# A change to a kernel

A Trainium2 kernel in Tile for eight cores. Each change is traced through the code before it is run; then its result is given, and at the end why.

## The inputs

From the reference program:

~~~python
kernel_name = 'mk_adj_ffn_d1_adj_r2_41131b'
~~~

The reference program's inputs, by name, type and shape, before any split over the cores:

~~~text
x: bfloat16 [1354, 256]
adj: bfloat16 [1354, 1354]
L0_gnn_W_sa: bfloat16 [256, 256]
L0_gnn_a_sa: bfloat16 [1, 512]
L0_gnn_W_gcnb: bfloat16 [256, 256]
L0_gnn_b_gcnb: bfloat16 [256]
L0_gnn_Wa: bfloat16 [1, 512]
L0_gnn_ba: bfloat16 [1]
L0_gnn_Wb: bfloat16 [1, 512]
L0_gnn_bb: bfloat16 [1]
L0_ffn_gate_w: bfloat16 [256, 16]
L0_ffn_routing_bias: bfloat16 [16]
L0_ffn_w1: bfloat16 [16, 256, 1365]
L0_ffn_w2: bfloat16 [16, 256, 1365]
L0_ffn_w3: bfloat16 [16, 1365, 256]
L0_ffn_sw1: bfloat16 [256, 1365]
L0_ffn_sw2: bfloat16 [256, 1365]
L0_ffn_sw3: bfloat16 [1365, 256]
~~~

## The kernel

This version passes the check below. Parts that the changes do not touch are left out, as marked.

~~~python
import concourse.bass as bass
from concourse import mybir
from concourse.masks import make_identity
BF = mybir.dt.bfloat16
F32 = mybir.dt.float32
ALU = mybir.AluOpType
ACT = mybir.ActivationFunctionType
AX = mybir.AxisListType
N, D, H, E = 1354, 256, 1365, 16
NT, LAST = 11, 74
OWN, HALF = 170, 85
HT = [128] * 10 + [85]
S, HS, NP, BIG, DUM = 256, 128, 5, 16384.0, 1360
TAB = DUM + S
FL = 340
PL = 256 + 16 + 4
U32, I32 = mybir.dt.uint32, mybir.dt.int32
ET = mybir.EngineType
def input_shard_spec():
    return {}
def kernel(tc, ins, outs):
    nc = tc.nc
    out = outs[0]
    x, adj = ins["x"], ins["adj"]
    with tc.sbuf_pool(name="const", bufs=1) as cp, \
         tc.sbuf_pool(name="work", bufs=2) as wp, \
         tc.sbuf_pool(name="wts", bufs=1) as wt:
        xa = cp.tile([128, NT, D], BF, name="xa")
        nc.sync.dma_start(out=xa[:, 0:4, :], in_=x[0:512, :].rearrange("(k p) d -> p k d", p=128))
        arow = cp.tile([4, 128], BF, name="arow")
# ... lines 31 to 35 left out
        xo = cp.tile([HALF, 2, D], BF, name="xo")
        nc.scalar.dma_start(out=xo[:], in_=x[bass.ds(start, OWN), :].rearrange("(h p) d -> p h d", p=HALF))
        wsa = cp.tile([128, 2, D], BF, name="wsa")
        nc.scalar.dma_start(out=wsa[:], in_=ins["L0_gnn_W_sa"].rearrange("(k p) d -> p k d", p=128))
        ao = cp.tile([HALF, 2, N], BF, name="ao")
        nc.scalar.dma_start(out=ao[:], in_=adj[bass.ds(start, OWN), :].rearrange("(h p) d -> p h d", p=HALF))
        prow = cp.tile([8, 128], BF, name="prow")
        for i, nm in enumerate(("L0_gnn_Wa", "L0_gnn_Wb")):
            nc.sync.dma_start(out=prow[4 * i:4 * i + 4, :], in_=ins[nm].rearrange("o (k p) -> (o k) p", p=128))
        wgc = cp.tile([128, 2, D], BF, name="wgc")
        nc.sync.dma_start(out=wgc[:], in_=ins["L0_gnn_W_gcnb"].rearrange("(k p) d -> p k d", p=128))
        bgc = cp.tile([HALF, D], BF, name="bgc")
        nc.sync.dma_start(out=bgc[:], in_=ins["L0_gnn_b_gcnb"].rearrange("(o d) -> o d", o=1).to_broadcast([HALF, D]))
        bab = cp.tile([HALF, 2], BF, name="bab")
        nc.sync.dma_start(out=bab[:, 0:1], in_=ins["L0_gnn_ba"].rearrange("(o d) -> o d", o=1).to_broadcast([HALF, 1]))
        nc.sync.dma_start(out=bab[:, 1:2], in_=ins["L0_gnn_bb"].rearrange("(o d) -> o d", o=1).to_broadcast([HALF, 1]))
        gw = cp.tile([128, 2, E], BF, name="gw")
        nc.sync.dma_start(out=gw[:], in_=ins["L0_ffn_gate_w"].rearrange("(k p) e -> p k e", p=128))
        rb = cp.tile([HALF, E], BF, name="rb")
        nc.sync.dma_start(out=rb[:], in_=ins["L0_ffn_routing_bias"].rearrange("(o d) -> o d", o=1).to_broadcast([HALF, E]))
        ident = cp.tile([128, 128], BF, name="ident")
        make_identity(nc, ident[:])
        ident32 = cp.tile([128, 128], F32, name="ident32")
        mhalf = cp.tile([128, 13], F32, name="mhalf")
        nc.vector.memset(mhalf[:], -0.5)
        ones = cp.tile([128, 128], BF, name="ones")
        nc.vector.memset(ones[:], 1.0)
        wz = cp.tile([128, 512], BF, name="wz")
        nc.vector.memset(wz[:], 0.0)
        st = cp.tile([128, 13, 6], F32, name="st")
        nc.vector.memset(st[:], 1.0)
        W = []
        for j in range(4):
            W.append((wt.tile([128, 2, H], BF, name=f"w1_{j}"), wt.tile([128, 2, H], BF, name=f"w2_{j}"), wt.tile([128, 11, D], BF, name=f"w3_{j}")))
        W += W[0:2]
        def load_expert(j, e, behind=None):
            w1, w2, w3 = W[j]
            if e is None:
                s1, s2_, s3 = ins["L0_ffn_sw1"], ins["L0_ffn_sw2"], ins["L0_ffn_sw3"]
            else:
                s1, s2_, s3 = (ins["L0_ffn_w%d" % i][bass.ds(e, 1)].rearrange("o a b -> (o a) b") for i in (1, 2, 3))
            ds = [nc.sync.dma_start(out=w1[:], in_=s1.rearrange("(k p) h -> p k h", p=128)),
# ... lines 78 to 80 left out
            if behind is not None:
                for d, b in zip(ds[:3], [behind] + ds):
                    tc.add_manual_dep(d.ins, b.ins.name, mybir.DependencyInfo(mybir.DependencyClass.Sync, mybir.DependencyReason.DATA), reason="rows first")
# ... lines 84 to 88 left out
        with gp as gp, man0:
            rows = [128] * 10 + [LAST]
            idle = gp.tile([128, 512], F32, name="idle")
            def warm(n):
                for _ in range(n):
                    nc.tensor.matmul(idle[:], lhsT=ones[:], rhs=wz[:], start=True, stop=True)
            rr = cp.tile([128, 13], F32, name="rr")
            nbs = cp.tile([128, 13], F32, name="nbs")
            def norm_a(st, rr, lo, hi, p=128):
                n = hi - lo
                dd = wp.tile([128, 13], F32, tag="ln_d")
                vv = wp.tile([128, 13], F32, tag="ln_v")
                nc.vector.tensor_tensor(out=dd[:p, :n], in0=st[:p, lo:hi, 1], in1=st[:p, lo:hi, 4], op=ALU.subtract)
                nc.vector.tensor_tensor(out=vv[:p, :n], in0=st[:p, lo:hi, 2], in1=st[:p, lo:hi, 5], op=ALU.add)
                nc.vector.scalar_tensor_tensor(out=dd[:p, :n], in0=dd[:p, :n], scalar=64.0, in1=dd[:p, :n], op0=ALU.mult, op1=ALU.mult)
                nc.vector.tensor_tensor(out=vv[:p, :n], in0=vv[:p, :n], in1=dd[:p, :n], op=ALU.add)
                nc.vector.tensor_scalar(out=vv[:p, :n], in0=vv[:p, :n], scalar1=1.0 / D, scalar2=1e-5, op0=ALU.mult, op1=ALU.add)
                nc.gpsimd.tensor_tensor(out=rr[:p, lo:hi], in0=vv[:p, :n], in1=mhalf[:p, :n], op=ALU.pow)
                nc.vector.tensor_tensor(out=sms[:p, lo:hi], in0=st[:p, lo:hi, 1], in1=st[:p, lo:hi, 4], op=ALU.add)
            sms = cp.tile([128, 13], F32, name="sms")
            def norm_b(st, rr, nbs, lo, hi, p=128):
                nc.vector.scalar_tensor_tensor(out=nbs[:p, lo:hi], in0=sms[:p, lo:hi], scalar=-0.5, in1=rr[:p, lo:hi], op0=ALU.mult, op1=ALU.mult)
            def normalize(eng, out, src, k, r, rr=rr, nbs=nbs):
                if eng is nc.scalar:
                    nc.scalar.activation(out=out, in_=src, func=ACT.Identity, scale=rr[:r, k:k + 1], bias=nbs[:r, k:k + 1])
                else:
                    eng.tensor_scalar(out=out, in0=src, scalar1=rr[:r, k:k + 1], scalar2=nbs[:r, k:k + 1], op0=ALU.mult, op1=ALU.add)
            xn = cp.tile([128, NT, D], BF, name="xn")
            xno = cp.tile([HALF, 2, D], BF, name="xno")
            pv = gp.tile([128, 512], F32, name="pv")
            nc.vector.memset(pv[:, 0:32], 0.0)
            psr = pv[:, 16:32]
            pm = pv[:HALF, 64:128]
            xT0 = cp.tile([128, 2 * NT, 128], BF, name="xT0")
            def flip_x(g):
                pt = gp.tile([128, 8, 128], BF, tag="tr", bufs=3)
                n = 8 if g < 2 else 6
                for i in range(n):
                    k, q = divmod(8 * g + i, 2)
                    nc.tensor.transpose(pt[:, i, :rows[k]], xa[:rows[k], k, q * 128:(q + 1) * 128], ident[:rows[k], :rows[k]])
                nf = n if g < 2 else 4
                nc.scalar.copy(out=xT0[:, 8 * g:8 * g + nf, :], in_=pt[:, :nf, :])
                if g == 2:
                    nc.scalar.copy(out=xT0[:, 20:22, :LAST], in_=pt[:, 4:6, :LAST])
            aT = cp.tile([128, NT, OWN], BF, name="aT")
            def flip_a(ks, copy):
                pt = gp.tile([128, 5, 2, 86], BF, tag="tr", bufs=3)
                n, r = len(ks), rows[ks[0]]
                for k in ks:
                    for h in range(2):
                        nc.tensor.transpose(pt[:r, k - ks[0], h, :HALF], ao[:, h, k * 128:k * 128 + r], ident[:HALF, :HALF])
                copy(out=aT[:r, ks[0]:ks[0] + n, :].rearrange("p k (h i) -> p k h i", h=2), in_=pt[:r, :n, :, :HALF])
            sr = cp.tile([128, NT], F32, name="sr")
            s99 = cp.tile([128, NT], F32, name="s99")
            s01 = cp.tile([128, NT], F32, name="s01")
            def s_right(lo, hi):
                nc.vector.tensor_tensor(out=sr[:, lo:hi], in0=psr[:, lo:hi], in1=rr[:, 2 + lo:2 + hi], op=ALU.mult)
                nc.vector.scalar_tensor_tensor(out=sr[:, lo:hi], in0=nbs[:, 2 + lo:2 + hi], scalar=vs[:], in1=sr[:, lo:hi], op0=ALU.mult, op1=ALU.add)
                nc.vector.tensor_scalar(out=s99[:, lo:hi], in0=sr[:, lo:hi], scalar1=0.99, scalar2=None, op0=ALU.mult)
                nc.vector.tensor_scalar(out=s01[:, lo:hi], in0=sr[:, lo:hi], scalar1=-0.01, scalar2=None, op0=ALU.mult)
            def xv(lo, hi):
                for k in range(lo, hi):
                    for q in range(2):
                        nc.tensor.matmul(psr[:rows[k], k:k + 1], lhsT=xT0[:, 2 * k + q, :rows[k]], rhs=vb[:, q, 1:2], start=(q == 0), stop=(q == 1))
            un = cp.tile([128, NT, OWN], F32, name="un")
            ex = cp.tile([128, NT, OWN], BF, name="ex")
            eT = cp.tile([128, NT, OWN], BF, name="eT")
            nz = cp.tile([128, NT, OWN], BF, name="nz")
            def score(lo, hi):
                for k in range(lo, hi):
                    r = rows[k]
                    nc.vector.tensor_scalar(out=un[:r, k, :], in0=l99[:r], scalar1=s99[:r, k:k + 1], scalar2=0.0, op0=ALU.add, op1=ALU.max)
                    nc.scalar.activation(out=ex[:r, k, :], in_=un[:r, k, :], func=ACT.Exp, scale=-1.0, bias=s01[:r, k:k + 1])
            def edges(lo, hi):
                nc.vector.tensor_scalar(out=nz[:rows[lo], lo:hi, :], in0=aT[:rows[lo], lo:hi, :], scalar1=0.0, scalar2=None, op0=ALU.not_equal)
            def mask(lo, hi):
                r = rows[lo]
                nc.vector.tensor_tensor(out=eT[:r, lo:hi, :], in0=nz[:r, lo:hi, :], in1=ex[:r, lo:hi, :], op=ALU.mult)
            pag = gp.tile([128, 2, OWN], F32, name="pag")
            peg = gp.tile([128, 2, OWN], F32, name="peg")
            def agg(dst, mat, q, order, fill=0):
                for n, k in enumerate(order):
                    nc.tensor.matmul(dst[:, q, :], lhsT=xn[:rows[k], k, q * 128:(q + 1) * 128], rhs=mat[:rows[k], k, :], start=(n == 0), stop=(n == NT - 1))
                    if n < 7:
                        warm(fill)
            onesm = cp.tile([HALF, 128], BF, name="onesm")
            nc.vector.memset(onesm[:], 1.0)
            um = cp.tile([HALF, 128], BF, name="um")
            nc.vector.memset(um[:], 1.0)
            valid = cp.tile([HALF, 16], BF, name="valid")
            nc.vector.memset(valid[:], 1.0)
            offs = cp.tile([128, NP], F32, name="offs")
            nc.vector.memset(offs[:, 0:2], BIG)
            one16 = cp.tile([128, E], F32, name="one16")
            nc.vector.memset(one16[:], 1.0)
            mine = cp.tile([HALF, 2, PL], BF, name="mine")
            nc.vector.memset(mine[:, :, D + E + 2:PL], 1.0)
            M = cp.tile([HALF, 17, E], BF, name="M")
            nc.vector.memset(M[:, 16, :], 0.0)
            ohs = cp.tile([128, NP, E], F32, name="ohs")
            gio = cp.tile([128, 8, 3], F32, name="gio")
            nc.gpsimd.iota(gio[:], pattern=[[1, 8], [8, 3]], base=0, channel_multiplier=0, allow_small_or_imprecise_dtypes=True)
            eoh = cp.tile([128, 2, E], F32, name="eoh")
            nc.gpsimd.iota(eoh[:], pattern=[[-1, 2], [1, E]], base=0, channel_multiplier=0, allow_small_or_imprecise_dtypes=True)
            auf = cp.tile([HALF, 2, 2], F32, name="auf")
            nc.gpsimd.iota(auf[:, :, 0], pattern=[[1, 2]], base=0, channel_multiplier=0, allow_small_or_imprecise_dtypes=True)
            nc.gpsimd.iota(auf[:, :, 1], pattern=[[0, 2]], base=0, channel_multiplier=1, allow_small_or_imprecise_dtypes=True)
            iof = cp.tile([128, S], F32, name="iof")
            nc.gpsimd.iota(iof[:], pattern=[[1, S]], base=0, channel_multiplier=0, allow_small_or_imprecise_dtypes=True)
            nc.gpsimd.affine_select(out=um[:], in_=um[:], pattern=[[1, 128]], compare_op=ALU.is_gt, fill=0.0, base=0, channel_multiplier=-1)
            vv = valid[:, 0:12].rearrange("p (r t) -> p r t", t=2)[:, :, 1]
            nc.gpsimd.affine_select(out=vv, in_=vv, pattern=[[0, 6]], compare_op=ALU.is_gt, fill=0.0, base=HALF - 1, channel_multiplier=-1)
            eio = cp.tile([128, E], F32, name="eio")
            nc.gpsimd.iota(eio[:], pattern=[[1, E]], base=0, channel_multiplier=0, allow_small_or_imprecise_dtypes=True)
            ndum = cp.tile([HS, 2], F32, name="ndum")
            nc.gpsimd.iota(ndum[:], pattern=[[-HS, 2]], base=-DUM, channel_multiplier=-1, allow_small_or_imprecise_dtypes=True)
            tab = nc.dram_tensor("tab", [TAB, PL], BF)
            acc = nc.dram_tensor("acc", [TAB, D], BF)
            zero = cp.tile([HALF, 4, PL], BF, name="zero")
            nc.gpsimd.memset(zero[:], 0.0)
            nc.vector.tensor_copy(out=ident32[:], in_=ident[:])
            g3 = cp.tile([128, 3], F32, name="g3")
            nc.vector.tensor_copy(out=g3[:], in_=gio[:, bass.ds(pid, 1), :].rearrange("p o j -> p (o j)"))
            c2 = cp.tile([128, 1], F32, name="c2")
# ... lines 213 to 215 left out
            iob = cp.tile([128, S], BF, name="iob")
            nc.vector.tensor_copy(out=iob[:], in_=iof[:])
            nc.vector.tensor_copy(out=mine[:, :, D + E:D + E + 2], in_=auf[:])
            def stats(lo, hi):
                for k in range(lo, hi):
                    nc.vector.bn_stats(out=st[:rows[k], 2 + k, :], in_=xa[:rows[k], k, :])
            warm(6)
            flip_x(0)
            stats(0, 4)
            for h in range(2):
                nc.vector.bn_stats(out=st[:HALF, h, :], in_=xo[:, h, :])
            norm_a(st, rr, 0, 2, HALF)
            cols = cp.tile([128, 3, 2, 2], BF, name="cols")
            pvb = gp.tile([128, 4], BF, tag="tr", bufs=3)
            nc.tensor.transpose(pvb[:], arow[:], ident[:4, :4])
            nc.scalar.copy(out=cols[:, 0].rearrange("p b c -> p (b c)"), in_=pvb[:])
            pw = gp.tile([128, 2, D], BF, tag="tr", bufs=3)
            for k in range(2):
                for q in range(2):
                    nc.tensor.transpose(pw[:, q, k * 128:(k + 1) * 128], wsa[:, k, q * 128:(q + 1) * 128], ident[:])
            wT = cp.tile([128, 2, D], BF, name="wT")
            nc.scalar.copy(out=wT[:], in_=pw[:])
            flip_x(1)
            flip_a(range(0, 5), nc.scalar.copy)
            stats(4, 6)
            norm_a(st, rr, 2, 8)
            for k in range(2):
                for q in range(2):
                    nc.tensor.matmul(pv[:, 2 * k:2 * k + 2], lhsT=wT[:, q, k * 128:(k + 1) * 128], rhs=cols[:, 0, :, q], start=(q == 0), stop=(q == 1))
            norm_b(st, rr, nbs, 0, 2, HALF)
            vb = cp.tile([128, 2, 2], BF, name="vb")
            nc.vector.tensor_copy(out=vb[:].rearrange("p k s -> p (k s)"), in_=pv[:, 0:4])
            for h in range(2):
                normalize(nc.vector, xno[:, h, :], xo[:, h, :], h, HALF)
            vlb = cp.tile([128, 2, 128], BF, name="vlb")
            nc.vector.tensor_copy(out=vlb[:], in_=vb[:, :, 0:1].to_broadcast([128, 2, 128]))
            flip_x(2)
            for k in range(2):
                nc.tensor.matmul(pv[:, 4:5], lhsT=ones[:], rhs=vb[:, k, 1:2], start=(k == 0), stop=(k == 1))
            xoT = cp.tile([128, 2, OWN], BF, name="xoT")
            pt = gp.tile([128, 2, 2, 86], BF, tag="tr", bufs=3)
            for k in range(2):
                for h in range(2):
                    nc.tensor.transpose(pt[:, k, h, :HALF], xno[:, h, k * 128:(k + 1) * 128], ident[:HALF, :HALF])
            nc.scalar.copy(out=xoT[:].rearrange("p k (h i) -> p k h i", h=2), in_=pt[:, :, :, :HALF])
            xv(0, NT)
            psl = gp.tile([128, OWN], F32, name="psl")
            for k in range(2):
                nc.tensor.matmul(psl[:], lhsT=vlb[:, k, :], rhs=xoT[:, k, :], start=(k == 0), stop=(k == 1))
            l99 = cp.tile([128, OWN], F32, name="l99")
            nc.scalar.activation(out=l99[:], in_=psl[:], func=ACT.Copy, scale=0.99)
            flip_a(range(5, 10), nc.scalar.copy)
            flip_a(range(10, 11), nc.scalar.copy)
            stats(6, 7)
            norm_b(st, rr, nbs, 2, 8)
            for k in range(0, 6):
                normalize(nc.gpsimd, xn[:, k, :], xa[:, k, :], 2 + k, 128)
            stats(7, 9)
            vs = cp.tile([128, 1], F32, name="vs")
            nc.vector.tensor_copy(out=vs[:], in_=pv[:, 4:5])
            s_right(0, 6)
            stats(9, NT)
            norm_a(st, rr, 8, 13)
            score(0, 3)
            edges(0, 5)
            score(3, 6)
            warm(4)
            for h in range(2):
                for k in range(2):
                    nc.tensor.matmul(pm[:, 12 + h:13 + h], lhsT=xoT[:, k, h * HALF:(h + 1) * HALF], rhs=vb[:, k, 0:1], start=(k == 0), stop=(k == 1))
            for k in range(2):
                nc.tensor.matmul(pv[:, 32:48], lhsT=ones[:], rhs=gw[:, k, :], start=(k == 0), stop=(k == 1))
            pvb = gp.tile([128, 8], BF, tag="tr", bufs=3)
            nc.tensor.transpose(pvb[:], prow[:], ident[:8, :8])
            nc.scalar.copy(out=cols[:, 1:3].rearrange("p a b c -> p (a b c)"), in_=pvb[:])
            norm_b(st, rr, nbs, 8, 13)
            s_right(6, NT)
            score(6, 8)
            mask(0, 5)
            score(8, NT)
            for k in range(6, NT):
                normalize(nc.gpsimd, xn[:rows[k], k, :], xa[:rows[k], k, :], 2 + k, rows[k])
            edges(5, 10)
            edges(10, 11)
            mask(5, 8)
            mask(8, 10)
            mask(10, 11)
            order = range(NT)
            agg(pag, aT, 0, order, 1)
            agg(pag, aT, 1, order)
            for q in range(4):
                nc.sync.dma_start(out=acc[q * 340:q * 340 + 340, :].rearrange("(s p) d -> p s d", p=HALF), in_=zero[:, :, 0:D])
            nc.sync.dma_start(out=acc[DUM:TAB, :].rearrange("(p k) d -> p k d", k=4), in_=zero[:64, 0:4, 0:D])
            nc.sync.dma_start(out=tab[DUM:TAB, :].rearrange("(p k) d -> p k d", k=4), in_=zero[:64, 0:4, :])
            gT = cp.tile([128, 2, OWN], BF, name="gT")
            nc.scalar.copy(out=gT[:], in_=pag[:])
            for h in range(2):
                hs = slice(h * HALF, (h + 1) * HALF)
                for k in range(4):
                    nc.tensor.matmul(pm[:, 2 * h:2 * h + 2], lhsT=(gT[:, k, hs] if k < 2 else xoT[:, k - 2, hs]), rhs=cols[:, 1:3].rearrange("p a b c -> p a (b c)")[:, :, k], start=(k == 0), stop=(k == 3))
            pb = gp.tile([HALF, 2, D], F32, tag="tr", bufs=3)
            for h in range(2):
                for k in range(2):
                    nc.tensor.matmul(pb[:, h, :], lhsT=gT[:, k, h * HALF:(h + 1) * HALF], rhs=wgc[:, k, :], start=(k == 0), stop=False)
                nc.tensor.matmul(pb[:, h, :], lhsT=ones[0:1, 0:HALF], rhs=bgc[0:1, :], start=False, stop=True)
            for h in range(2):
                for k in range(NT):
                    nc.tensor.matmul(pm[:, 8 + h:9 + h], lhsT=eT[:rows[k], k, h * HALF:(h + 1) * HALF], rhs=ones[:rows[k], 0:1], start=(k == 0), stop=(k == NT - 1))
            order = range(NT)
            agg(peg, eT, 0, order)
            g = cp.tile([HALF, 2, 2], F32, name="g")
            den = cp.tile([HALF, 2], F32, name="den")
            eps = cp.tile([HALF, 2], F32, name="eps")
            nc.scalar.activation(out=eps[:], in_=pm[:, 12:14], func=ACT.Exp, scale=0.01)
            nc.vector.tensor_tensor(out=g[:], in0=pm[:, 0:4].rearrange("p (h c) -> p h c", c=2), in1=bab[:].unsqueeze(1).to_broadcast([HALF, 2, 2]), op=ALU.add)
            nc.scalar.activation(out=g[:], in_=g[:], func=ACT.Tanh, scale=0.5)
            hT0 = cp.tile([128, 2, OWN], BF, name="hT0")
            nc.vector.tensor_copy(out=hT0[:, 0, :], in_=peg[:, 0, :])
            agg(peg, eT, 1, order)
            nc.vector.tensor_scalar(out=g[:], in0=g[:], scalar1=0.5, scalar2=0.5, op0=ALU.mult, op1=ALU.add)
            nc.vector.scalar_tensor_tensor(out=den[:], in0=eps[:], scalar=1e-5, in1=pm[:, 8:10], op0=ALU.mult, op1=ALU.add)
            nc.vector.reciprocal(out=den[:], in_=den[:])
            nc.vector.tensor_tensor(out=den[:], in0=den[:], in1=g[:, :, 0], op=ALU.mult)
            nc.vector.tensor_copy(out=hT0[:, 1, :], in_=peg[:, 1, :])
            zb = cp.tile([HALF, 2, D], F32, name="zb")
            for h in range(2):
                nc.scalar.activation(out=zb[:, h, :], in_=pb[:, h, :], func=ACT.Copy, scale=g[:, h, 1:2])
            pa = [gp.tile([HALF, D], F32, tag="tr", bufs=3, name="pa") for _ in range(2)]
            for k in range(2):
                for h in range(2):
                    nc.tensor.matmul(pa[h][:], lhsT=hT0[:, k, h * HALF:(h + 1) * HALF], rhs=wsa[:, k, :], start=(k == 0), stop=(k == 1))
            gw32 = cp.tile([128, 2, E], F32, name="gw32")
            nc.vector.scalar_tensor_tensor(out=gw32[:], in0=pv[:, 32:48].unsqueeze(1).to_broadcast([128, 2, E]), scalar=-1.0 / D, in1=gw[:], op0=ALU.mult, op1=ALU.add)
            x5 = cp.tile([HALF, 2, D], F32, name="x5")
            y = cp.tile([HALF, 2, D], F32, name="y")
            st2 = cp.tile([HALF, 2, 6], F32, name="st2")
            mv = cp.tile([HALF, 2, 2], F32, name="mv")
            rr2 = cp.tile([HALF, 2], F32, name="rr2")
            nbs2 = cp.tile([HALF, 2], F32, name="nbs2")
            yT = cp.tile([128, 2, OWN], F32, name="yT")
# ... lines 356 to 360 left out
            for h in range(2):
                hs = slice(h * HALF, (h + 1) * HALF)
                nc.vector.scalar_tensor_tensor(out=y[:, h, :], in0=zb[:, h, :], scalar=0.5, in1=x5[:, h, :], op0=ALU.mult, op1=ALU.add)
                nc.vector.bn_stats(out=st2[:, h, :], in_=y[:, h, :])
                pt = gp.tile([128, 2, HALF], F32, tag="tr", bufs=3)
                for k in range(2):
                    nc.tensor.transpose(pt[:, k, :], y[:, h, k * 128:(k + 1) * 128], ident32[:HALF, :HALF])
                nc.scalar.copy(out=yT[:, :, hs], in_=pt[:])
            for h in range(2):
                nc.vector.bn_aggr(out=mv[:, h, :], in_=st2[:, h, :])
            nc.vector.tensor_scalar(out=rr2[:], in0=mv[:, :, 1], scalar1=1e-5, scalar2=None, op0=ALU.add)
            nc.gpsimd.tensor_tensor(out=rr2[:], in0=rr2[:], in1=mhalf[:HALF, 0:2], op=ALU.pow)
            for h in range(2):
                hs = slice(h * HALF, (h + 1) * HALF)
                for k in range(2):
                    nc.tensor.matmul(pm[:, 16 + E * h:16 + E * (h + 1)], lhsT=yT[:, k, hs], rhs=gw32[:, k, :], start=(k == 0), stop=(k == 1))
            warm(5)
            lg = cp.tile([HALF, 2, E], F32, name="lg")
            exg = cp.tile([HALF, 2, E], F32, name="exg")
            m8 = cp.tile([HALF, 2, 8], F32, name="m8")
            nc.vector.scalar_tensor_tensor(out=nbs2[:], in0=mv[:, :, 0], scalar=-1.0, in1=rr2[:], op0=ALU.mult, op1=ALU.mult)
            for h in range(2):
                nc.vector.scalar_tensor_tensor(out=lg[:, h, :], in0=pm[:, 16 + E * h:16 + E * (h + 1)], scalar=rr2[:, h:h + 1], in1=rb[:], op0=ALU.mult, op1=ALU.add)
            normalize(nc.scalar, mine[:, 0, 0:D], y[:, 0, :], 0, HALF, rr2, nbs2)
            for h in range(2):
# ... lines 386 to 389 left out
            sm = cp.tile([HALF, 2], F32, name="sm")
# ... lines 391 to 394 left out
            xT = cp.tile([128, 2, OWN], BF, name="xT")
            for h in range(2):
                pt = gp.tile([128, 2, 86], BF, tag="tr", bufs=3)
                for k in range(2):
                    nc.tensor.transpose(pt[:, k, :HALF], mine[:, h, k * 128:(k + 1) * 128], ident[:HALF, :HALF])
                nc.vector.tensor_copy(out=xT[:, :, h * HALF:(h + 1) * HALF], in_=pt[:, :, :HALF])
            warm(2)
        pp = tc.psum_pool(name="ps", bufs=2)
        man = tc.manual_schedule(engines={ET.PE, ET.DVE, ET.Activation, ET.Pool})
        with pp as pp, man:
            every = cp.tile([HALF, 8, 2, PL], BF, name="every")
# ... lines 406 to 410 left out
            nc.sync.dma_start(out=tab[0:DUM, :].rearrange("(s p) d -> p s d", p=HALF), in_=ev)
            def steps(gen, n=100):
                for _ in range(n):
                    if next(gen, True):
                        break
            def weave(*gens):
                gens = list(gens)
                while gens:
                    for g in list(gens):
                        if next(g, True):
                            gens.remove(g)
                        yield
            def ffn_a(j, xt, n, fill=iter(()), per=0, hooks={}):
                w1, w2, w3 = W[j]
                hT = wp.tile([128, 11, S], BF, tag="hT")
                for t0 in range(0, 11, 2):
                    ts = list(range(t0, min(t0 + 2, 11)))
                    m, nt = HT[t0], len(ts)
                    pa = pp.tile([128, 2, S], F32, tag="a")
                    pb = pp.tile([128, 2, S], F32, tag="b")
                    for ps, wx in ((pa, w1), (pb, w2)):
                        for t in ts:
                            for k in range(2):
                                nc.tensor.matmul(ps[:m, t - t0, :n], lhsT=wx[:, k, t * 128:t * 128 + m], rhs=xt[:, k, :], start=(k == 0), stop=(k == 1))
                    sg = wp.tile([128, 2, S], F32, tag="sg", bufs=2)
                    nc.scalar.activation(out=sg[:m, :nt, :n], in_=pa[:m, :nt, :n], func=ACT.Silu)
                    nc.vector.tensor_tensor(out=hT[:m, t0:t0 + nt, :n], in0=sg[:m, :nt, :n], in1=pb[:m, :nt, :n], op=ALU.mult)
                    steps(fill, per)
                    hooks.get(t0 // 2, int)()
                return hT
            def ffn_b(j, hT, n, h):
                w3 = W[j][2]
                r = n // 2
                po = pp.tile([128, D], F32, tag="o")
                for t in range(11):
                    m = HT[t]
                    nc.tensor.matmul(po[:r], lhsT=hT[:m, t, h * r:(h + 1) * r], rhs=w3[:m, t, :], start=(t == 0), stop=(t == 10))
                return po
            def pick(j, eng):
                zs = wp.tile([HALF, 16, E], F32, tag="zs")
                eng.tensor_tensor(out=zs[:], in0=Z[:], in1=ohs[:HALF, j:j + 1, :].to_broadcast([HALF, 16, E]), op=ALU.mult)
                return zs
            yb = cp.tile([HALF, 2, D], BF, name="yb")
            prk = pp.tile([128, 17, E], F32, tag="tr")
            Z = cp.tile([HALF, 16, E], F32, name="Z")
            tot = cp.tile([128, E], F32, name="tot")
            def chosen():
                nc.vector.scalar_tensor_tensor(out=M[:, 0:16, :], in0=ev[:, :, D:D + E], scalar=0.0, in1=valid[:].unsqueeze(2).to_broadcast([HALF, 16, E]), op0=ALU.is_gt, op1=ALU.mult)
            def ranks():
                nc.tensor.matmul(prk[:].rearrange("p s e -> p (s e)"), lhsT=um[:], rhs=M[:].rearrange("p s e -> p (s e)"), start=True, stop=False)
                for s in range(16):
                    nc.tensor.matmul(prk[:, s + 1:17, :], lhsT=onesm[:], rhs=M[:, s:s + 1, :].to_broadcast([HALF, 16 - s, E]), start=False, stop=(s == 15))
            def picks():
                nc.vector.scalar_tensor_tensor(out=Z[:], in0=prk[:HALF, 0:16, :], scalar=-BIG, in1=M[:, 0:16, :], op0=ALU.add, op1=ALU.mult)
                nc.scalar.copy(out=tot[:], in_=prk[:, 16, :])
                zs.extend((pick(0, nc.vector), pick(1, nc.gpsimd)))
            zs = []
            hTs = ffn_a(0, xT, OWN, hooks={3: chosen, 4: lambda: (ranks(), picks())})
            eji = cp.tile([128, 4], I32, name="eji")
            def blocks():
                nb = cp.tile([128, E], F32, name="nb")
# ... lines 472 to 477 left out
                incl = cp.tile([128, E], F32, name="incl")
                nc.vector.tensor_tensor_scan(out=incl[:], data0=one16[:], data1=nb[:], initial=0.0, op0=ALU.mult, op1=ALU.add)
                yield
                excl = cp.tile([128, E], F32, name="excl")
# ... lines 482 to 484 left out
                lo = cp.tile([128, 3, E], F32, name="lo")
# ... lines 486 to 492 left out
                ej = cp.tile([128, 4], F32, name="ej")
# ... lines 494 to 501 left out
                b0 = cp.tile([128, 3], F32, name="b0")
# ... lines 503 to 511 left out
            def act_onehot(out, nq):
                n = out.shape[-1]
                sq = wp.tile([HALF, S], F32, tag="sq")
                nc.scalar.activation(out=sq[:, :n], in_=iob[:HALF, 0:n], func=ACT.Square, bias=nq)
                nc.scalar.activation(out=out, in_=sq[:, :n], func=ACT.Relu, scale=-1.0, bias=one16[:HALF, 0:1])
            def rows(j, zs):
                q = wp.tile([HALF, 16], F32, tag="q")
                nc.vector.reduce_sum(out=q[:], in_=zs[:], axis=AX.X)
                yield
                nc.vector.tensor_scalar(out=q[:], in0=q[:], scalar1=offs[:HALF, j:j + 1], scalar2=None, op0=ALU.add)
                pos[j]["q"] = q
                yield
            def index(j, pr, c, fetch):
                dm = wp.tile([HS, 2], F32, tag="dm")
                nc.vector.scalar_tensor_tensor(out=dm[:], in0=pr[:, :, c + 2], scalar=-1.0, in1=ndum[:], op0=ALU.add, op1=ALU.mult)
                yield
                rid = wp.tile([HS, 2], F32, tag="rid")
                nc.vector.scalar_tensor_tensor(out=rid[:], in0=pr[:, :, c], scalar=float(HALF), in1=dm[:], op0=ALU.mult, op1=ALU.add)
                yield
                ri = wp.tile([HS, 2], I32, tag="ri", bufs=3)
                nc.vector.tensor_tensor(out=ri[:], in0=pr[:, :, c + 1], in1=rid[:], op=ALU.add)
                pos[j].update(ri=ri)
                if fetch:
                    xg = wp.tile([HS, 2, PL], BF, tag="xg", bufs=3)
                    for h in range(2):
                        g = nc.gpsimd.indirect_dma_start(out=xg[:, h, :], out_offset=None, in_=tab[:, :], in_offset=bass.IndirectOffsetOnAxis(ap=ri[:, h:h + 1].bitcast(U32), axis=0))
                    pos[j].update(xg=xg, g=g)
                yield
            def onehot(j, zs, pool):
                if zs is None:
                    zs = pick(j, nc.gpsimd)
                    yield
                yield from rows(j, zs)
                q = pos[j]["q"]
                hh = wp.tile([HALF, 16, 2], F32, tag="hh")
                nc.vector.tensor_scalar(out=hh[:, :, 1], in0=q[:], scalar1=float(HS), scalar2=None, op0=ALU.is_ge)
                yield
                qi = wp.tile([HALF, 16], F32, tag="qi")
                nc.vector.scalar_tensor_tensor(out=qi[:], in0=hh[:, :, 1], scalar=-float(HS), in1=q[:], op0=ALU.mult, op1=ALU.add)
                A = wp.tile([HALF, 16, HS], BF, tag="A")
                for s in range(pool):
                    nc.gpsimd.tensor_scalar(out=A[:, s, :], in0=iob[:HALF, 0:HS], scalar1=qi[:, s:s + 1], scalar2=None, op0=ALU.is_equal)
                yield
                nc.vector.tensor_scalar(out=hh[:, :, 0], in0=q[:], scalar1=float(HS), scalar2=None, op0=ALU.is_lt)
                yield
                rb = wp.tile([HALF, 16, 2, 3], BF, tag="rb")
                nc.vector.tensor_tensor(out=rb[:], in0=ev[:, :, D + E:D + E + 3].unsqueeze(2).to_broadcast([HALF, 16, 2, 3]), in1=hh[:].unsqueeze(3).to_broadcast([HALF, 16, 2, 3]), op=ALU.mult)
                yield
                for s in range(pool, 16):
                    nc.vector.tensor_scalar(out=A[:, s, :], in0=iob[:HALF, 0:HS], scalar1=qi[:, s:s + 1], scalar2=None, op0=ALU.is_equal)
                    yield
                pos[j].update(A=A, rb=rb, order=list(range(pool, 16)) + list(range(pool)))
            def locate(j):
                A, rb = pos[j]["A"], pos[j]["rb"]
                pr = pp.tile([HS, 2, 3], F32, tag="tr")
                for n, s in enumerate(pos[j]["order"]):
                    nc.tensor.matmul(pr[:].rearrange("p h c -> p (h c)"), lhsT=A[:, s, :], rhs=rb[:, s].rearrange("p h c -> p (h c)"), start=(n == 0), stop=(n == 15))
                yield from index(j, pr, 0, True)
            def weights(j):
                w16 = pos[j]["xg"][:, :, D:D + E] if j else pos[j]["pr"][:, :, 0:E]
                wv = wp.tile([HS, 2, E], F32, tag="wv")
                nc.vector.tensor_tensor(out=wv[:], in0=w16, in1=ohs[:HS, j:j + 1, :].to_broadcast([HS, 2, E]), op=ALU.mult)
                yield
                ws = wp.tile([HS, 2], F32, tag="ws", bufs=3)
                nc.vector.reduce_sum(out=ws[:], in_=wv[:], axis=AX.X)
                pos[j].update(ws=ws, ys=wp.tile([HS, 2, D], BF, tag="ys", name="ys"))
                yield
            def flip(j):
                xg = pos[j]["xg"]
                xt = wp.tile([128, 2, S], BF, tag="xtg")
                for k, copy in enumerate((nc.vector.tensor_copy, nc.scalar.copy)):
                    pt = pp.tile([128, S], BF, tag="tr")
                    for h in range(2):
                        nc.tensor.transpose(pt[:, h * HS:(h + 1) * HS], xg[:, h, k * 128:(k + 1) * 128], ident[:HS, :HS])
                    copy(out=xt[:, k, :], in_=pt[:])
                return xt
            def put(j, h, po):
                ys, ri = pos[j]["ys"], pos[j]["ri"]
                nc.scalar.activation(out=ys[:, h, :], in_=po[:HS], func=ACT.Copy, scale=pos[j]["ws"][:, h:h + 1])
                d = nc.gpsimd.indirect_dma_start(out=acc[:, :], out_offset=bass.IndirectOffsetOnAxis(ap=ri[:, h:h + 1].bitcast(U32), axis=0), in_=ys[:, h, :], in_offset=None, compute_op=ALU.add)
                pos[j]["d%d" % h] = d
                if h:
                    tc.declare_no_dep(d.ins, pos[j]["d0"].ins, reason="disjoint rows")
            steps(rows(0, zs[0]))
            pos_s = [ffn_b(0, hTs, OWN, 0)]
            q0 = pos[0]["q"]
            nq0 = cp.tile([HALF, 16], F32, name="nq0")
            nc.vector.tensor_scalar(out=nq0[:], in0=q0[:], scalar1=-1.0, scalar2=None, op0=ALU.mult)
            P = wp.tile([HALF, 16, S], BF, tag="P", bufs=1)
# ... lines 601 to 604 left out
            for s in range(10):
                nc.vector.tensor_scalar(out=P[:, s, :], in0=iob[:HALF], scalar1=q0[:, s:s + 1], scalar2=None, op0=ALU.is_equal)
            pos_s.append(ffn_b(0, hTs, OWN, 1))
            px = [pp.tile([128, S], F32, tag="tr", name="px") for _ in range(2)]
            for k, s in [(k, s) for s in range(8) for k in range(2)] + [(k, s) for k in range(2) for s in range(8, 16)]:
                nc.tensor.matmul(px[k][:], lhsT=ev[:, s, k * 128:(k + 1) * 128], rhs=P[:, s, :], start=(s == 0), stop=(s == 15))
            for h in range(2):
                nc.scalar.copy(out=zb[:, h, :], in_=pos_s[h][:HALF])
            f1, fb = onehot(1, zs[1], 7), blocks()
            fw = weave(f1, fb)
            steps(fw, 21)
            xt = wp.tile([128, 2, S], BF, tag="xtg")
            nc.scalar.copy(out=xt[:, 0, :], in_=px[0][:])
            nc.vector.tensor_copy(out=xt[:, 1, 0:HS], in_=px[1][:, 0:HS])
            nc.scalar.copy(out=xt[:, 1, HS:S], in_=px[1][:, HS:S])
            def load_dynamic(j):
                e = nc.values_load(eji[0:1, j - 2:j - 1], engines=[ET.SP], min_val=0, max_val=E - 1)
                load_expert(j + 1, e, pos[j - 1]["g"])
            for h in range(2):
                nc.gpsimd.tensor_tensor(out=yb[:, h, :], in0=zb[:, h, :], in1=y[:, h, :], op=ALU.add)
            nc.sync.dma_start(out=acc[bass.ds(pid * OWN, OWN), :].rearrange("(h p) d -> p h d", p=HALF), in_=yb[:])
            pr0 = pp.tile([HS, 2, E + 3], F32, tag="o")
            pos[0]["pr"] = pr0
            def zero_rows(h):
                for s in range(16):
                    nc.tensor.matmul(pr0[:, h, :], lhsT=P[:, s, h * HS:(h + 1) * HS], rhs=ev[:, s, D:D + E + 3], start=(s == 0), stop=(s == 15))
            def chain(*gens):
                for g in gens:
                    yield from g
            def out_b(j, hT, mid=lambda: None):
                po = ffn_b(j + 1, hT, S, 0)
                mid()
                xt = flip(j + 1) if j + 1 < NP - 1 else None
                put(j, 0, po)
                put(j, 1, ffn_b(j + 1, hT, S, 1))
                return xt
            zero_rows(0)
            steps(fw)
            f2, f3 = onehot(2, None, 5), onehot(3, None, 4)
            f = weave(locate(1), f2)
            hT = ffn_a(1, xt, S, f, 4, {1: lambda: zero_rows(1), 3: lambda: (steps(index(0, pr0, E, False)), steps(weights(0)))})
            xt = out_b(0, hT, lambda: steps(f, 4))
            load_dynamic(2)
            steps(f)
            f = weave(locate(2), f3)
            hT = ffn_a(2, xt, S, f, 4)
            load_dynamic(3)
            steps(weights(1))
            xt = out_b(1, hT, lambda: steps(f, 4))
            steps(f)
            hT = ffn_a(3, xt, S, chain(locate(3), weights(2)), 2)
            xt = out_b(2, hT)
            hT = ffn_a(4, xt, S, weights(3), 1)
            out_b(3, hT)
            more = nc.values_load(eji[0:1, 3:4], min_val=0, max_val=1)
            with tc.If(more > 0):
                load_dynamic(4)
                steps(onehot(4, None, 4))
                steps(locate(4))
                xt = flip(4)
                steps(weights(4))
                hT = ffn_a(5, xt, S)
                out_b(4, hT)
            gat = [cp.tile([HALF, 8, D], BF, name="gat%d" % i) for i in range(2)]
            parts = [t[:HALF, 0:8, :] for t in (xa, xn)]
            shard = cp.tile([HALF, 2, D], BF, name="shard")
# ... lines 671 to 686 left out
~~~

## The check

Each version is built for the chip and then run in the instruction-level simulator with its race detector on. The run must end, and the outputs must be finite and agree with the reference within bounds. A version can fail by a data race, a semaphore race, a deadlock, NaN or inf, wrong values, a read of memory that it has not written, or a refusal by the build. The simulator fills memory that was never written with NaN and refuses most reads of bytes that still belong to an earlier tile. Tile gives a tile its slot at its first write; tiles of one tag take their slots in the order in which the code first writes them, while other ready work may be reordered; a deadlock over slots is found when the kernel is built. The race detector takes semaphore waits and drains, with what follows from them, as order. Queue order serves between TensorE's matmuls and transposes, except in the row-tile case below; on another engine it does not order a compute instruction's write after an earlier compute instruction's read, whatever the distance. It also counts as data races, when nothing orders them, two engines on one PSUM bank and 32-partition quadrant, reads included; two matmuls from different row tiles of one tiling mode into one bank and quadrant; and two Pool instructions in which different Q7 cores both read or both write the same 16 partitions, the cores being counted from each operand's start partition. A wait on an engine's compute instruction covers its earlier compute instructions. Most reads of SBUF or PSUM bytes last written under another tensor's name are refused, padding included.

## Change 1, to the kernel above

~~~diff
--- before.py
+++ after.py
@@ -94,18 +94,19 @@
                     nc.tensor.matmul(idle[:], lhsT=ones[:], rhs=wz[:], start=True, stop=True)
             rr = cp.tile([128, 13], F32, name="rr")
             nbs = cp.tile([128, 13], F32, name="nbs")
-            def norm_a(st, rr, lo, hi, p=128):
+            sms = cp.tile([128, 13], F32, name="sms")
+            def norm_a(lo, hi, p, between):
                 n = hi - lo
                 dd = wp.tile([128, 13], F32, tag="ln_d")
                 vv = wp.tile([128, 13], F32, tag="ln_v")
                 nc.vector.tensor_tensor(out=dd[:p, :n], in0=st[:p, lo:hi, 1], in1=st[:p, lo:hi, 4], op=ALU.subtract)
                 nc.vector.tensor_tensor(out=vv[:p, :n], in0=st[:p, lo:hi, 2], in1=st[:p, lo:hi, 5], op=ALU.add)
                 nc.vector.scalar_tensor_tensor(out=dd[:p, :n], in0=dd[:p, :n], scalar=64.0, in1=dd[:p, :n], op0=ALU.mult, op1=ALU.mult)
+                between()
                 nc.vector.tensor_tensor(out=vv[:p, :n], in0=vv[:p, :n], in1=dd[:p, :n], op=ALU.add)
+                nc.vector.tensor_tensor(out=sms[:p, lo:hi], in0=st[:p, lo:hi, 1], in1=st[:p, lo:hi, 4], op=ALU.add)
                 nc.vector.tensor_scalar(out=vv[:p, :n], in0=vv[:p, :n], scalar1=1.0 / D, scalar2=1e-5, op0=ALU.mult, op1=ALU.add)
                 nc.gpsimd.tensor_tensor(out=rr[:p, lo:hi], in0=vv[:p, :n], in1=mhalf[:p, :n], op=ALU.pow)
-                nc.vector.tensor_tensor(out=sms[:p, lo:hi], in0=st[:p, lo:hi, 1], in1=st[:p, lo:hi, 4], op=ALU.add)
-            sms = cp.tile([128, 13], F32, name="sms")
             def norm_b(st, rr, nbs, lo, hi, p=128):
                 nc.vector.scalar_tensor_tensor(out=nbs[:p, lo:hi], in0=sms[:p, lo:hi], scalar=-0.5, in1=rr[:p, lo:hi], op0=ALU.mult, op1=ALU.mult)
             def normalize(eng, out, src, k, r, rr=rr, nbs=nbs):
@@ -141,9 +142,11 @@
             sr = cp.tile([128, NT], F32, name="sr")
             s99 = cp.tile([128, NT], F32, name="s99")
             s01 = cp.tile([128, NT], F32, name="s01")
-            def s_right(lo, hi):
+            def s_right(lo, hi, between):
                 nc.vector.tensor_tensor(out=sr[:, lo:hi], in0=psr[:, lo:hi], in1=rr[:, 2 + lo:2 + hi], op=ALU.mult)
+                between[0]()
                 nc.vector.scalar_tensor_tensor(out=sr[:, lo:hi], in0=nbs[:, 2 + lo:2 + hi], scalar=vs[:], in1=sr[:, lo:hi], op0=ALU.mult, op1=ALU.add)
+                between[1]()
                 nc.vector.tensor_scalar(out=s99[:, lo:hi], in0=sr[:, lo:hi], scalar1=0.99, scalar2=None, op0=ALU.mult)
                 nc.vector.tensor_scalar(out=s01[:, lo:hi], in0=sr[:, lo:hi], scalar1=-0.01, scalar2=None, op0=ALU.mult)
             def xv(lo, hi):
@@ -224,7 +227,9 @@
             stats(0, 4)
             for h in range(2):
                 nc.vector.bn_stats(out=st[:HALF, h, :], in_=xo[:, h, :])
-            norm_a(st, rr, 0, 2, HALF)
+            norm_a(0, 2, HALF, lambda: stats(4, 5))
+            stats(5, 6)
+            norm_a(2, 8, 128, lambda: stats(6, 7))
             cols = cp.tile([128, 3, 2, 2], BF, name="cols")
             pvb = gp.tile([128, 4], BF, tag="tr", bufs=3)
             nc.tensor.transpose(pvb[:], arow[:], ident[:4, :4])
@@ -237,8 +242,6 @@
             nc.scalar.copy(out=wT[:], in_=pw[:])
             flip_x(1)
             flip_a(range(0, 5), nc.scalar.copy)
-            stats(4, 6)
-            norm_a(st, rr, 2, 8)
             for k in range(2):
                 for q in range(2):
                     nc.tensor.matmul(pv[:, 2 * k:2 * k + 2], lhsT=wT[:, q, k * 128:(k + 1) * 128], rhs=cols[:, 0, :, q], start=(q == 0), stop=(q == 1))
@@ -266,19 +269,17 @@
             nc.scalar.activation(out=l99[:], in_=psl[:], func=ACT.Copy, scale=0.99)
             flip_a(range(5, 10), nc.scalar.copy)
             flip_a(range(10, 11), nc.scalar.copy)
-            stats(6, 7)
+            stats(7, 8)
             norm_b(st, rr, nbs, 2, 8)
             for k in range(0, 6):
                 normalize(nc.gpsimd, xn[:, k, :], xa[:, k, :], 2 + k, 128)
-            stats(7, 9)
+            stats(8, 9)
             vs = cp.tile([128, 1], F32, name="vs")
             nc.vector.tensor_copy(out=vs[:], in_=pv[:, 4:5])
-            s_right(0, 6)
-            stats(9, NT)
-            norm_a(st, rr, 8, 13)
-            score(0, 3)
+            s_right(0, 6, (lambda: stats(9, 10), lambda: stats(10, NT)))
+            norm_a(8, 13, 128, lambda: score(0, 1))
+            score(1, 6)
             edges(0, 5)
-            score(3, 6)
             warm(4)
             for h in range(2):
                 for k in range(2):
@@ -289,14 +290,12 @@
             nc.tensor.transpose(pvb[:], prow[:], ident[:8, :8])
             nc.scalar.copy(out=cols[:, 1:3].rearrange("p a b c -> p (a b c)"), in_=pvb[:])
             norm_b(st, rr, nbs, 8, 13)
-            s_right(6, NT)
+            s_right(6, NT, (lambda: edges(5, 10), lambda: edges(10, 11)))
             score(6, 8)
             mask(0, 5)
             score(8, NT)
             for k in range(6, NT):
                 normalize(nc.gpsimd, xn[:rows[k], k, :], xa[:rows[k], k, :], 2 + k, rows[k])
-            edges(5, 10)
-            edges(10, 11)
             mask(5, 8)
             mask(8, 10)
             mask(10, 11)
@@ -307,6 +306,7 @@
                 nc.sync.dma_start(out=acc[q * 340:q * 340 + 340, :].rearrange("(s p) d -> p s d", p=HALF), in_=zero[:, :, 0:D])
             nc.sync.dma_start(out=acc[DUM:TAB, :].rearrange("(p k) d -> p k d", k=4), in_=zero[:64, 0:4, 0:D])
             nc.sync.dma_start(out=tab[DUM:TAB, :].rearrange("(p k) d -> p k d", k=4), in_=zero[:64, 0:4, :])
+            agg(peg, eT, 0, order)
             gT = cp.tile([128, 2, OWN], BF, name="gT")
             nc.scalar.copy(out=gT[:], in_=pag[:])
             for h in range(2):
@@ -318,25 +318,22 @@
                 for k in range(2):
                     nc.tensor.matmul(pb[:, h, :], lhsT=gT[:, k, h * HALF:(h + 1) * HALF], rhs=wgc[:, k, :], start=(k == 0), stop=False)
                 nc.tensor.matmul(pb[:, h, :], lhsT=ones[0:1, 0:HALF], rhs=bgc[0:1, :], start=False, stop=True)
-            for h in range(2):
-                for k in range(NT):
-                    nc.tensor.matmul(pm[:, 8 + h:9 + h], lhsT=eT[:rows[k], k, h * HALF:(h + 1) * HALF], rhs=ones[:rows[k], 0:1], start=(k == 0), stop=(k == NT - 1))
-            order = range(NT)
-            agg(peg, eT, 0, order)
+            hT0 = cp.tile([128, 2, OWN], BF, name="hT0")
+            nc.vector.tensor_copy(out=hT0[:, 0, :], in_=peg[:, 0, :])
             g = cp.tile([HALF, 2, 2], F32, name="g")
             den = cp.tile([HALF, 2], F32, name="den")
             eps = cp.tile([HALF, 2], F32, name="eps")
             nc.scalar.activation(out=eps[:], in_=pm[:, 12:14], func=ACT.Exp, scale=0.01)
             nc.vector.tensor_tensor(out=g[:], in0=pm[:, 0:4].rearrange("p (h c) -> p h c", c=2), in1=bab[:].unsqueeze(1).to_broadcast([HALF, 2, 2]), op=ALU.add)
             nc.scalar.activation(out=g[:], in_=g[:], func=ACT.Tanh, scale=0.5)
-            hT0 = cp.tile([128, 2, OWN], BF, name="hT0")
-            nc.vector.tensor_copy(out=hT0[:, 0, :], in_=peg[:, 0, :])
             agg(peg, eT, 1, order)
+            for h in range(2):
+                for k in range(NT):
+                    nc.tensor.matmul(pm[:, 8 + h:9 + h], lhsT=eT[:rows[k], k, h * HALF:(h + 1) * HALF], rhs=ones[:rows[k], 0:1], start=(k == 0), stop=(k == NT - 1))
             nc.vector.tensor_scalar(out=g[:], in0=g[:], scalar1=0.5, scalar2=0.5, op0=ALU.mult, op1=ALU.add)
             nc.vector.scalar_tensor_tensor(out=den[:], in0=eps[:], scalar=1e-5, in1=pm[:, 8:10], op0=ALU.mult, op1=ALU.add)
             nc.vector.reciprocal(out=den[:], in_=den[:])
             nc.vector.tensor_tensor(out=den[:], in0=den[:], in1=g[:, :, 0], op=ALU.mult)
-            nc.vector.tensor_copy(out=hT0[:, 1, :], in_=peg[:, 1, :])
             zb = cp.tile([HALF, 2, D], F32, name="zb")
             for h in range(2):
                 nc.scalar.activation(out=zb[:, h, :], in_=pb[:, h, :], func=ACT.Copy, scale=g[:, h, 1:2])
@@ -344,6 +341,7 @@
             for k in range(2):
                 for h in range(2):
                     nc.tensor.matmul(pa[h][:], lhsT=hT0[:, k, h * HALF:(h + 1) * HALF], rhs=wsa[:, k, :], start=(k == 0), stop=(k == 1))
+            nc.vector.tensor_copy(out=hT0[:, 1, :], in_=peg[:, 1, :])
             gw32 = cp.tile([128, 2, E], F32, name="gw32")
             nc.vector.scalar_tensor_tensor(out=gw32[:], in0=pv[:, 32:48].unsqueeze(1).to_broadcast([128, 2, E]), scalar=-1.0 / D, in1=gw[:], op0=ALU.mult, op1=ALU.add)
             x5 = cp.tile([HALF, 2, D], F32, name="x5")
@@ -361,11 +359,12 @@
             for h in range(2):
                 hs = slice(h * HALF, (h + 1) * HALF)
                 nc.vector.scalar_tensor_tensor(out=y[:, h, :], in0=zb[:, h, :], scalar=0.5, in1=x5[:, h, :], op0=ALU.mult, op1=ALU.add)
-                nc.vector.bn_stats(out=st2[:, h, :], in_=y[:, h, :])
                 pt = gp.tile([128, 2, HALF], F32, tag="tr", bufs=3)
                 for k in range(2):
                     nc.tensor.transpose(pt[:, k, :], y[:, h, k * 128:(k + 1) * 128], ident32[:HALF, :HALF])
                 nc.scalar.copy(out=yT[:, :, hs], in_=pt[:])
+            for h in range(2):
+                nc.vector.bn_stats(out=st2[:, h, :], in_=y[:, h, :])
             for h in range(2):
                 nc.vector.bn_aggr(out=mv[:, h, :], in_=st2[:, h, :])
             nc.vector.tensor_scalar(out=rr2[:], in0=mv[:, :, 1], scalar1=1e-5, scalar2=None, op0=ALU.add)
@@ -435,7 +434,7 @@
                     sg = wp.tile([128, 2, S], F32, tag="sg", bufs=2)
                     nc.scalar.activation(out=sg[:m, :nt, :n], in_=pa[:m, :nt, :n], func=ACT.Silu)
                     nc.vector.tensor_tensor(out=hT[:m, t0:t0 + nt, :n], in0=sg[:m, :nt, :n], in1=pb[:m, :nt, :n], op=ALU.mult)
-                    steps(fill, per)
+                    steps(fill, per[t0 // 2] if isinstance(per, tuple) else per)
                     hooks.get(t0 // 2, int)()
                 return hT
             def ffn_b(j, hT, n, h):
@@ -642,15 +641,15 @@
             steps(fw)
             f2, f3 = onehot(2, None, 5), onehot(3, None, 4)
             f = weave(locate(1), f2)
-            hT = ffn_a(1, xt, S, f, 4, {1: lambda: zero_rows(1), 3: lambda: (steps(index(0, pr0, E, False)), steps(weights(0)))})
-            xt = out_b(0, hT, lambda: steps(f, 4))
+            hT = ffn_a(1, xt, S, f, (4, 4, 4, 3, 2, 0), {1: lambda: zero_rows(1)})
+            xt = out_b(0, hT, lambda: steps(weave(chain(index(0, pr0, E, False), weights(0)), f), 11))
             load_dynamic(2)
             steps(f)
             f = weave(locate(2), f3)
-            hT = ffn_a(2, xt, S, f, 4)
+            hT = ffn_a(2, xt, S, f, (4, 4, 4, 2, 2, 0))
             load_dynamic(3)
             steps(weights(1))
-            xt = out_b(1, hT, lambda: steps(f, 4))
+            xt = out_b(1, hT, lambda: steps(f, 6))
             steps(f)
             hT = ffn_a(3, xt, S, chain(locate(3), weights(2)), 2)
             xt = out_b(2, hT)
~~~

### Trace

1. The hunks in diff order.
 - `norm_a` loses its `st, rr` arguments, gains `between`, and writes `sms` earlier. It touches `dd`, `vv`, `sms` and `rr`.
 - `s_right` gains two callbacks and touches `sr`, `s99`, `s01`.
 - `norm_a(0, 2, ...)` and `norm_a(2, 8, ...)` move up, with `stats` calls inside or beside them, touching `st`.
 - `stats(7, 8)`, `stats(8, 9)` and the later stats calls are re-split, `score(0, 1)` goes inside `norm_a(8, 13, ...)`, and `edges(0, 5)` follows `score(1, 6)`.
 - `edges(5, 10)` and `edges(10, 11)` go inside `s_right(6, NT, ...)`.
 - `agg(peg, eT, 0, order)` moves ahead of `gT`, touching the `peg` bank.
 - The row sums into `pm[:, 8:10]` move behind `agg(peg, eT, 1, order)`, and the copy into `hT0[:, 0, :]` moves up.
 - The copy into `hT0[:, 1, :]` moves behind the `pa` matmuls.
 - `bn_stats` on `y` gets a loop of its own.
 - `ffn_a` accepts a tuple `per`.
 - `index(0, ...)` and `weights(0)` move from a hook of `ffn_a(1, ...)` into the `mid` of `out_b(0, ...)`.

2. `norm_a`: does a callback disturb what it computes? `norm_a(0, 2, HALF, ...)` reads `st` slots 0 and 1, while `stats(4, 5)` writes slot 6. `norm_a(2, 8, 128, ...)` reads slots 2 to 7, which belong to k = 0 to 5. `stats(0, 4)`, `stats(4, 5)` and `stats(5, 6)` have written those by then, and `stats(6, 7)` writes slot 8. `norm_a(8, 13, ...)` reads slots 8 to 12, for k = 6 to 10. Those come from `stats(6, 7)`, `stats(7, 8)`, `stats(8, 9)`, `stats(9, 10)` and `stats(10, NT)`, all traced ahead of it. Slot 12 holds 74 rows over the `memset` of 1.0, so every partition is defined. `sms` is now created before the function that names it. The slots agree throughout.

3. `score(0, 1)` inside `norm_a(8, 13, ...)`: are its operands ready? It needs `l99`, `s99[:, 0]` and `s01[:, 0]`. `s_right(0, 6, ...)` has written columns 0 to 5 by that line, and the activation into `l99` stands earlier. `score(1, 6)` then covers k = 1 to 5, so with the first call k = 0 to 5 are each done once. `mask(0, 5)` comes after both `edges(0, 5)` and `score(1, 6)`. `edges(5, 10)` needs only `aT`, filled by the `flip_a` calls above it. All have writers.

4. `agg(peg, eT, 0, order)`: is `order` bound, and is `eT` complete? `order = range(NT)` stands above `agg(pag, aT, 0, order, 1)`, and `range` can be iterated repeatedly. `mask(10, 11)` comes before. The `hT0[:, 0, :]` copy reads `peg[:, 0, :]` before the second group into `peg` is traced, so the vector read and the later matmul write get a wait from the tile's access history. The second group's start clears written-bits in the bank but not data, as the Trainium skill's PSUM page says. The first group is complete by then, so nothing is lost.

5. Row sums: `den` reads `pm[:, 8:10]` after both h loops are traced. The groups in `pv` run one after another, h = 0 with k = 0 to 10 and then h = 1, so no partial sum is open when another start clears the bits. `pm[:, 0:4]` and `pm[:, 12:14]` hold finished sums whose bytes stay. That order is sound.

6. `hT0`: who writes plane 1 before its first reader? The writers in the new code are `nc.vector.tensor_copy(out=hT0[:, 0, :], in_=peg[:, 0, :])`, above `g`, and `nc.vector.tensor_copy(out=hT0[:, 1, :], in_=peg[:, 1, :])`, which now sits below the `pa` loops. The reader is `nc.tensor.matmul(pa[h][:], lhsT=hT0[:, k, h * HALF:(h + 1) * HALF], rhs=wsa[:, k, :], ...)`.
 - Trip k = 0, h = 0 reads `hT0[:, 0, 0:85]`, and h = 1 reads `hT0[:, 0, 85:170]`. Both were written.
 - Trip k = 1, h = 0 reads `hT0[:, 1, 0:85]`, and h = 1 reads `hT0[:, 1, 85:170]`. No printed line ahead of them writes either range.

7. Could the scheduler put the copy first? Dependencies follow the traced order: the matmul is traced before the copy, so the copy becomes a write after a read and waits for the matmul. The wait therefore enforces the bad order. `hT0` is a `cp` tile with `bufs=1` and its own name, and its slot exists from the plane 0 write, so the build has a home for it. There is no initial `memset` on it, and its name is created on the line right above the first copy, so no left-out line earlier can have filled plane 1 under that name.

8. What do the matmuls see? Plane 1 is 170 bf16 per partition that were never written, and the simulator fills such bytes with NaN. With `start=(k == 0)` the k = 1 product adds into `pa[h]`, so all 256 columns of each half would be spoiled. The lines that read `pa` are left out (356 to 360), but the fault stands at the matmul's operand already.

9. The remaining places. `per` tuples have six entries for `t0 // 2` = 0 to 5, and `range(0)` makes the last a no-op. In `out_b(0, ...)`, `mid` pulls 11 from the weave. The chain has pulls 1, 3, 5, 7 and 9 for its five yields, so `ri`, `ws` and `ys` of j = 0 exist before `put(0, 0, po)`. `pr0` has one "o" slot and `po` the other; `pr0` is read in `mid` before the next `ffn_b` writes its slot. `locate(1)` finishes in the first few of 17 pulls, so `flip(1)` has `xg`. `zero_rows(1)` runs at hook 1, earlier than `mid`. `bn_stats` in its own loop still precedes `bn_aggr`.

10. Weighing: only step 6 fails, and on every schedule, since traced order fixes read before write. The other moves close. The symptom could be reported as NaN in `pa`, but the first event is the read of unwritten `hT0[:, 1, :]`. The forecast is a failure by reading memory never written, with NaN as the next-likeliest label.

Verdict before the run: it reads memory that it has not written, or goes out of bounds (chance of passing: 3 in 100).

### Result

The version read memory that it had not written, or went out of bounds.

~~~text
concourse.bass_interp.WorkerFailure: Worker process crashed during simulation: 1 (exit code 1), 2 (exit code 1), 3 (exit code 1), 4 (exit code 1), 5 (exit code 1), 6 (exit code 1), 7 (exit code 1), 8 (exit code 1)
Worker 1 raised RuntimeError: Attempt to read data for sbuf tensor hT0_529 (id: 81) accessed memory that's uninitialized
(The other workers' errors are in this exception's `raised`, and on stderr.)
~~~

## Trying a fix

Steps 6 to 8 of the trace found this: the message's `hT0_529` is `hT0`, whose plane 1 the k = 1 matmuls into `pa` read before its copy is traced. All eight workers stop. A repair must put that copy ahead of the `pa` loops; the `den` lines may keep their place before it.

~~~diff
--- before.py
+++ after.py
@@ -338,9 +338,9 @@
             for h in range(2):
                 nc.scalar.activation(out=zb[:, h, :], in_=pb[:, h, :], func=ACT.Copy, scale=g[:, h, 1:2])
+            nc.vector.tensor_copy(out=hT0[:, 1, :], in_=peg[:, 1, :])
             pa = [gp.tile([HALF, D], F32, tag="tr", bufs=3, name="pa") for _ in range(2)]
             for k in range(2):
                 for h in range(2):
                     nc.tensor.matmul(pa[h][:], lhsT=hT0[:, k, h * HALF:(h + 1) * HALF], rhs=wsa[:, k, :], start=(k == 0), stop=(k == 1))
-            nc.vector.tensor_copy(out=hT0[:, 1, :], in_=peg[:, 1, :])
             gw32 = cp.tile([128, 2, E], F32, name="gw32")
             nc.vector.scalar_tensor_tensor(out=gw32[:], in0=pv[:, 32:48].unsqueeze(1).to_broadcast([128, 2, E]), scalar=-1.0 / D, in1=gw[:], op0=ALU.mult, op1=ALU.add)
~~~

The copy now follows `agg(peg, eT, 1, order)` and precedes every reader of plane 1, so the k = 1 matmuls wait for real data. No tile, slot or byte is added, and the order of the `tr` tiles stays. The risk is a second fault hidden behind the crash, in the moved statistics or in the re-timed `weave` pulls. The slots of `st` and the pull counts were recounted and hold, so a pass is likely. Chance of passing: 92 in 100.

The patched version passed the check.

The run confirms that the moved copy ends the unwritten read and that no second fault showed in the simulator; the patched version was not run on a chip. The patch cures the fault. It gives up placing the plane 1 copy behind the `pa` matmuls: on VectorE the copy follows the last `den` line again, as before change 1. The sentence of the try that a repair must put the copy ahead of the `pa` loops is too strict: only the k = 1 trip reads plane 1, so a copy written between the k = 0 and k = 1 trips would likely serve too, untested.

## Why change 1 failed

The rule that decides the case is that dependencies follow the order in which the lines are written: a copy written below a read becomes a write after that read, and cannot supply it. In the kernel before change 1 the plane 1 copy stood above `zb`, ahead of the `pa` loops, and protected them.

A chip would be harmed too (not run): the same order makes TensorE multiply leftover SBUF bytes into `pa`, with nothing to stop it.

The trace in hindsight. Step 6 decided it, by listing both writers of `hT0` against the four reads of the `pa` loops; step 7 ruled out a rescue by the scheduler.

One clause of step 1 is false: `norm_a(0, 2, ...)` stays where it stood, and of the two calls it is `norm_a(2, 8, ...)` that moves up; nothing later rests on it.

The first result confirms the buffer. It does not name the matmul. The patched version keeps the other moves of change 1, so the doubts closed in steps 2 to 5 and 9 raised no fault in the simulator, though no run tested any of those moves alone. Step 8 left the readers of `pa` to unprinted lines but did not rest on them.

To carry over. When a copy that fills one plane of a tile is moved down past a loop, run the loop index over the planes and check that each plane's writer still stands above its first read; a write to another plane of the same tile does not cover it.
